# A change to a kernel

A Trainium2 kernel in raw Bass. Each change is traced through the code before it is run; then its result is given, and at the end why.

## The inputs

From the reference program:

~~~python
kernel_name = 'mk_decoder_postln_d2_seqx_r8_9d69ae'
~~~

The reference program's inputs, by name, type and shape:

~~~text
x: float32 [8, 256, 128]
ctx_768: float32 [8, 1601, 96]
mask_BxS2_bk0: bool [8, 1601]
L0_attn_Wq: float32 [128, 128]
L0_attn_Wk: float32 [128, 128]
L0_attn_Wv: float32 [128, 128]
L0_attn_Wo: float32 [128, 128]
L0_xattn_Wq: float32 [128, 128]
L0_xattn_bq: float32 [128]
L0_xattn_Wk: float32 [96, 128]
L0_xattn_bk: float32 [128]
L0_xattn_Wv: float32 [96, 128]
L0_xattn_bv: float32 [128]
L0_ffn_gate_w: float32 [32, 128]
L0_ffn_gate_bias: float32 [32]
L0_ffn_w_gate: float32 [32, 64, 128]
L0_ffn_w_up: float32 [32, 64, 128]
L0_ffn_w_down: float32 [32, 128, 64]
L0_ffn_sh_gate: float32 [128, 128]
L0_ffn_sh_up: float32 [128, 128]
L0_ffn_sh_down: float32 [128, 128]
L1_attn_W_q: float32 [128, 128]
L1_attn_b_q: float32 [128]
L1_attn_W_k: float32 [128, 128]
L1_attn_b_k: float32 [128]
L1_attn_W_v: float32 [128, 128]
L1_attn_b_v: float32 [128]
L1_attn_W_o: float32 [128, 128]
L1_attn_b_o: float32 [128]
L1_attn_rel_k_table: float32 [5, 8]
L1_attn_rel_v_table: float32 [5, 8]
L1_xattn_Wq: float32 [768, 128]
L1_xattn_bq: float32 [768]
L1_xattn_Wk: float32 [768, 96]
L1_xattn_bk: float32 [768]
L1_xattn_Wv: float32 [768, 96]
L1_xattn_bv: float32 [768]
L1_xattn_Wo: float32 [128, 768]
L1_xattn_bo: float32 [128]
L1_ffn_gate_W: float32 [8, 128]
L1_ffn_expert_W: float32 [8, 128, 128]
L1_ffn_out_W: float32 [128, 128]
~~~

## The kernel

This version passes the check below. Parts that the changes do not touch are left out, as marked.

~~~python
from contextlib import ExitStack
import concourse.bass as bass
from concourse import mybir
F32 = mybir.dt.float32
F16 = mybir.dt.float16
BF16 = mybir.dt.bfloat16
I32 = mybir.dt.int32
U8 = mybir.dt.uint8
ALU = mybir.AluOpType
ACT = mybir.ActivationFunctionType
AX = mybir.AxisListType
P = 128
NB, SEQ, D = 8, 256, 128
QT = SEQ // P
CTX, DC = 1601, 96
NK = (CTX + P - 1) // P
LASTK = CTX - (NK - 1) * P
NH, HD = 16, 8
HALF = NH // 2
XH, XD = 12, 64
KE = DC + 3
SHIFT = DC
# ... lines 23 to 29 left out
NPAIR = (NK + 1) // 2
class Count:
    def __init__(self, sem, per):
        self.sem, self.per = sem, per
    def at(self, b, n):
        assert 1 <= n <= self.per, (n, self.per)
        return b.n * self.per + n
class Batch:
    def __init__(self, n, odd):
        self.n, self.odd = n, odd
    def plus(self, k):
        return Batch(self.n + k, (self.odd + k) % 2)
    def known(self, *which):
        return isinstance(self.n, int) and self.n in which
    def next_head(self, h):
        if h < XH:
            return self, h
        return (None, None) if self.known(NB - 1) else (self.plus(1), h - XH)
def weave(front, stream, weights, n_stream):
    total, done, b = sum(weights), 0, 0
    for w in weights:
        while (2 * b + 1) * total <= (2 * done + w) * n_stream and b < n_stream:
            next(stream)
            b += 1
        next(front)
        done += w
    while b < n_stream:
        next(stream)
        b += 1
def spans(n, *runs):
    out = [w for count, w in runs[:-1] for _ in range(count)]
    return out + [runs[-1][1]] * (n - len(out))
def chain(*parts):
    for p in parts:
        yield from p
def counted(pieces, n):
    taken = 0
    for p in pieces:
        taken += 1
        yield
# ... lines 70 to 75 stand in the diff
PART_BANK = [4, 0, 0, 4, 0, 4]
STEPS = (110, 119, 316, 48, 39)
SLOT = 32
GROUPS = NH // 4
LANES = P // SLOT
SHIFT_UNIT = 16.0
UP = 64.0
def key_block(g):
    if g < 8:
        return 0, [4 * (2 * (g // 4) + n) + g % 4 for n in range(2)]
    return 1, [4 * n + g - 8 for n in range(4)]
def row_block(g):
    if g < 4:
        return 0, [4 * n + g for n in range(4)]
    return 1, [4 * (2 * ((g - 4) // 4) + n) + (g - 4) % 4 for n in range(2)]
def decoder_kernel(nc, d, out, dve_steps):
    ctx = ExitStack()
    with ctx:
        def sb(name, shape, dt=F32):
            return ctx.enter_context(nc.sbuf_tensor(name, shape, dt))
        def count(name, per=1):
            return Count(ctx.enter_context(nc.semaphore(name)), per)
# ... lines 98 to 108 left out
        cx_hl = sb("cx_hl", [KE, 2 * CTX], F16)
        cx_tok = sb("cx_tok", [P, 2 * NK * (DC + 1)], F16)
# ... lines 111 to 114 left out
        def const(name, home=None, at=0):
# ... lines 116 to 120 left out
            early = ("ident", "rope", "tri", "corner", "xcol", "w0v", "w0o")
            (first_loads if name in early else up_loads if name in ("wg", "wu") else late if name == "wd" else loads).append((t, src))
            return t
        ident = const("ident")
# ... lines 125 to 127 left out
        before = const("before")
# ... lines 129 to 140 left out
        r1v = const("r1v", flat(xp[:]), XH * DC)
# ... lines 142 to 183 left out
        g_mat = sb("g_mat", [DC + 1, 1 + XH, D + 1])
# ... lines 185 to 191 left out
        class Side:
            def __init__(self, c):
# ... lines 194 to 198 left out
                self.nri = sb("nri" + c, [P, QT], I32)
                self.xmax = sb("xmax" + c, [P, QT, 4])
                self.xneg = sb("xneg" + c, [P, QT], F16)
                self.xo = sb("xo" + c, [DC + 1, SEQ])
                self.xr = sb("xr" + c, [P, QT])
        front, cross = Side("_f"), Side("_x")
        carrier = sb("carrier", [P, 1])
        qk_h = sb("qk_h", [P, 2, SEQ], F16)
        qk_l = sb("qk_l", [P, 2, SEQ], F16)
        slots = sb("slots", [P, 2, GROUPS, SEQ], F16)
        qs, ks = slots[:, 0, :, :], slots[:, 1, :, :]
        smax = sb("smax", [P, QT, NH])
        nms = sb("nms", [P, QT, NH, SLOT], F16)
        nm = nms[:, :, :, 0]
        rden = sb("rden", [P, SEQ])
        ot = sb("ot", [P, SEQ])
        tok1 = sb("tok1", [P, QT, 2, D])
        near = sb("near", [P, QT, 2, NH])
        prod = sb("prod", [P, QT, 2, D])
        esum = sb("esum", [P, QT, NH])
        wnear = sb("wnear", [P, QT, 2, 2, HALF * HD])
# ... lines 220 to 226 stand in the diff
        raw_tok = sb("raw_tok", [P, NK, DC + 1])
        for c, hl, tt_ in zip(contexts, (sb("c0_hl", [KE, 2 * CTX], F16), cx_hl), (sb("c0_tok", [P, 2 * NK * (DC + 1)], F16), cx_tok)):
            c.h, c.l = hl[:, 0:CTX], hl[0:DC, CTX:]
            c_tiles = tt_[:].rearrange("p (a c) -> p a c", c=DC + 1)
            c.tok_h, c.tok_l = c_tiles[:, 0:NK, :], c_tiles[:, NK:, :]
        xp_l = sb("xp_l", [P, 3, 2 * SEQ], F16)
        x0q_h = sb("x0q_h", [KE, 1, SEQ], F16)
        x0q_l = sb("x0q_l", [KE, 1, SEQ], F16)
        sg = sb("sg", [P, QT, NE])
        sc = sb("sc", [P, QT, NE])
        g2 = sb("g2", [P, 2, QT * NG, 2])
        g1 = sb("g1", [P, 6, QT, NG])
        gr = sb("gr", [P, 3, QT, NG, NG])
        msk = sb("msk", [P, QT, NE])
        rep = sb("rep", [P, QT, NE])
        v8 = sb("v8", [P, QT, 8])
        comb = sb("comb", [P, QT, NE])
        wsum = sb("wsum", [P, QT])
        combt = sb("combt", [NE, SEQ])
        combm = sb("combm", [NE, SEQ], BF16)
# ... lines 247 to 261 left out
        ps = ctx.enter_context(nc.psum_tensor("ps", [P, 8, 512], F32))
        def bank(i, rows=P, c0=0, n=512):
            return ps[0:rows, i, c0:c0 + n]
# ... lines 265 to 278 left out
        def xp_high(n, k_, c0, w):
            return xp[0:k_, n % 3, :].bitcast(BF16)[:, 2 * c0 + 1:2 * (c0 + w):2]
# ... lines 281 to 318 left out
        sa_y = both("sa_y", 1)
        sa_r = both("sa_r", 1)
        sa_ne = count("sa_ne")
        sa_nx = count("sa_nx")
        sa_w = count("sa_w")
        c_hi = count("c_hi")
        c_ext = count("c_ext")
        c_lo = count("c_lo")
        tok_hi = count("tok_hi")
        tok_lo = count("tok_lo")
        def heads_(name, per):
            return [count(f"{name}0", per), count(f"{name}1", per * XH)]
        xa_q = heads_("xa_q", 1)
        xa_qh = heads_("xa_qh", 1)
        xa_ql = heads_("xa_ql", 1)
        xa_x = [count("xa_x0", 8), count("xa_x1", 7 * XH)]
        xa_xd = [count("xa_xd0", 8), count("xa_xd1", 7 * XH)]
        xa_nm = heads_("xa_nm", 1)
        xa_mr = heads_("xa_mr", 1)
        xa_mc = heads_("xa_mc", 1)
        xa_s = heads_("xa_s", NPAIR)
# ... lines 340 to 345 stand in the diff
        up_hi = ctx.enter_context(nc.semaphore("up_hi"))
        up_lo = ctx.enter_context(nc.semaphore("up_lo"))
        up_made = ctx.enter_context(nc.semaphore("up_made"))
        loaded_up = ctx.enter_context(nc.semaphore("loaded_up"))
        me_xh = count("me_xh")
        me_xl = count("me_xl")
        me_l = count("me_l")
        me_t = count("me_t")
        me_c = count("me_c")
        me_ct = count("me_ct")
        me_c3 = count("me_c3")
        me_gu = count("me_gu", EC + 1)
        me_tn = count("me_tn", EC + 1)
        me_cb = count("me_cb", EC // 2)
        me_cc = count("me_cc", EC // 2)
        me_h = count("me_h", EC + 1)
        me_d = count("me_d")
        me_yt = count("me_yt")
        me_y = count("me_y")
        ff_l = count("ff_l")
        ff_d = count("ff_d")
# ... lines 367 to 371 left out
        def run(eng, sublayer, begin=lambda part, i=None: None):
# ... lines 373 to 376 left out
            def fronts(b, stream, n, *parts):
                weave(chain(*(part(k, b.plus(-2) if k == 5 else b) for k in parts)), stream, weights(*parts), n)
# ... lines 379 to 387 left out
            with eng.Fori(2, NB, 2) as i:
                begin(2, i)
                for odd in range(2):
                    b = Batch(i + odd, odd)
                    stream = chain(part(6, b.plus(-2)), part(4, b.plus(-1)))
# ... lines 393 to 396 left out
            stream = chain(part(6, last.plus(-1)), part(4, last))
            for _ in range(PIECES[6] + IN_X0):
                next(stream)
            fronts(last.plus(1), stream, PIECES[4] - IN_X0, 5)
# ... lines 401 to 413 left out
        PIECES = [SA + QUOTIENTS + NORM, 17 + NORM, EC + 4 + ROUTING + EC // 4 + NORM, SA + QUOTIENTS + NORM, CUT * NPAIR, 2 + FFN + NORM,
                  (XH - CUT) * NPAIR, 10, LOADING + 2 * XH + 4, 2 + NORM]
        TOTAL = XH * NPAIR
        @block.sync
        def _(sp):
# ... lines 419 to 425 left out
            def load_context(b):
                if not b.known(0):
                    sp.wait_ge(c_lo.sem, c_lo.at(b.plus(-1), 1))
                    sp.wait_ge(c_ext.sem, c_ext.at(b.plus(-1), 1))
                sp.dma_start(ct32[0:DC, :], d["ctxT"][at_(b)].rearrange("a c k -> (a c) k")).then_inc(ct_in.sem, 16)
                sp.dma_start(mrow_u8[DC + 2:DC + 3, :], d["mask"][at_(b), :]).then_inc(ct_in.sem, 16)
            def load_tokens(b):
                if not b.known(0):
                    sp.wait_ge(tok_lo.sem, tok_lo.at(b.plus(-1), 1))
                sp.dma_start(raw_tok[:, 0:NK - 1, 0:DC],
                             d["ctx"][at_(b), 0:(NK - 1) * P, :].rearrange("a (t p) c -> p (a t) c", p=P)).then_inc(tok_in.sem, 16)
                sp.dma_start(raw_tok[0:LASTK, NK - 1, 0:DC],
                             d["ctx"][at_(b), (NK - 1) * P:CTX, :].rearrange("a k c -> (a k) c")).then_inc(tok_in.sem, 16)
# ... lines 439 to 441 left out
            def following(b):
                sp.wait_ge(xs_ready[1].sem, xs_ready[1].at(b, 1))
                load_x(b.plus(1))
                load_context(b.plus(1))
                load_tokens(b.plus(1))
# ... lines 447 to 462 left out
            store(last.plus(-2))
            store(last.plus(-1))
# ... lines 465 to 467 left out
        def _(pe):
# ... lines 469 to 471 left out
            def folding(_):
# ... lines 473 to 484 left out
                for h in range(XH):
                    if h >= 2:
                        pe.wait_ge(unfolded, 2 * (1 + XH) + h - 1)
                    mm(bank(2 + h % 2, DC, 0, D), x1wv[:, h, :], x1wo[:, h, :], start=True, stop=True)
                    mm(ps[DC:DC + 1, 2 + h % 2, 0:D], x1b[:, 2, h:h + 1], x1wo[:, h, :], start=True, stop=True,
# ... lines 490 to 498 left out
            def transposes(b, n):
# ... lines 500 to 503 left out
                for t in range(QT):
                    m = nc.tensor.transpose(bank(4 if n == 4 else 5, P, t * P, P), source[n][:, t, :], ident)
                m.then_inc(tr_ready[n].sem, 1)
            def self_attention(b, i):
                xt = front.xt
# ... lines 509 to 511 left out
                if i == 0 and not b.known(0):
                    pe.wait_ge(sa_r[1].sem, sa_r[1].at(b.plus(-1), 1))
# ... lines 514 to 558 left out
                for g in range(0, 12, 2):
                    for n in (g, g + 1):
                        if n >= 3:
                            pe.wait_ge(sa_xd[i].sem, sa_xd[i].at(b, n - 2))
                        elif i == 1 and n:
# ... lines 564 to 595 left out
                def scores(pair):
                    for g in pair:
# ... lines 598 to 601 left out
                        kt, heads = key_block(g)
                        o = tiles(bank(6 + g % 2), SEQ)[:, :, 0:P + i] if kt == 0 else tiles(bank(6 + g % 2))
                        rule = trib[:, 2 * i, 0:o.shape[2]]
                        mm(o, identb[:], rule.unsqueeze(1).to_broadcast([P, len(heads), rule.shape[1]]), start=True, stop=False, skip_group_check=True)
                    for k in range(len(heads)):
                        for g in pair:
                            kt, heads = key_block(g)
                            w = SEQ if kt == 0 else P
                            h = heads[k]
                            rows = slice(SLOT * (h % LANES), SLOT * (h % LANES + 1))
                            m = mm(tiles(bank(6 + g % 2), w)[:, k, :], ks[rows, h // LANES, kt * P:(kt + 1) * P], qs[rows, h // LANES, SEQ - w:],
# ... lines 613 to 615 left out
                def values(g):
                    pe.wait_ge(sa_l[i].sem, sa_l[i].at(b, g + 1))
                    kt, heads = key_block(g)
                    n = SEQ if kt == 0 else P
                    for k, h in enumerate(heads):
                        o = bank(5, P, (h // HALF) * SEQ + SEQ - n, n)
                        high, cols = pr_high(g)[:, k * n:(k + 1) * n], slice(k * n, (k + 1) * n)
                        mm(o, value_of(v_h, kt, h), high, start=(g == 0 and k == 0), stop=False, skip_group_check=True)
                        mm(o, value_of(v_l, kt, h), high, start=False, stop=False, skip_group_check=True)
                        m = mm(o, value_of(v_h, kt, h), pr_l[:, g % 4, cols], start=False, stop=(kt == 1), skip_group_check=True)
# ... lines 626 to 634 left out
                if i == 1:
                    pe.wait_ge(sa_w.sem, sa_w.at(b, 1))
                    for f in range(2):
                        for t in range(QT):
                            m = mm(bank(5, P, f * SEQ + t * P, P), wnear[:, t, f, :, :].rearrange("p a n -> p (a n)"),
                                   ident, start=False, stop=True, skip_group_check=True)
# ... lines 641 to 650 left out
            def context_attention(b):
# ... lines 652 to 655 left out
                mm(bank(6, KE, 0, SEQ), a_mat[:, 0, :], front.xt[:, 1:1 + SEQ], start=True, stop=True).then_inc(xa_q[0].sem, 1)
# ... lines 657 to 669 left out
                for t in range(QT):
                    m = mm(bank(5, 1, t * P, P), front.xneg[:, t:t + 1], ident16[:], start=(t == 0), stop=True, skip_group_check=True)
                m.then_inc(xa_mr[0].sem, 1)
                yield
                def values(p):
                    pe.wait_ge(xa_l[0].sem, xa_l[0].at(b, p + 1))
                    for j, (kt, k_) in enumerate(pair_tiles(p)):
                        o, cols = bank(5, DC + 1, 0, SEQ), slice(j * SEQ, (j + 1) * SEQ)
                        mm(o, c.tok_h[0:k_, kt, :], pr_high(p)[0:k_, cols], start=(kt == 0), stop=False, skip_group_check=True)
                        mm(o, c.tok_l[0:k_, kt, :], pr_high(p)[0:k_, cols], start=False, stop=False, skip_group_check=True)
                        m = mm(o, c.tok_h[0:k_, kt, :], pr_l[0:k_, p % 4, cols], start=False, stop=(kt == NK - 1), skip_group_check=True)
                    if p == NPAIR - 1:
                        m.then_inc(xa_pv[0].sem, 1)
# ... lines 683 to 685 left out
                for p in range(NPAIR):
                    if p >= 2:
                        pe.wait_ge(xa_e[0].sem, xa_e[0].at(b, p - 1))
                    for j, (kt, k_) in enumerate(pair_tiles(p)):
                        o = bank(6 + p % 2, k_, j * SEQ, SEQ)
                        cols = slice(kt * P, kt * P + k_)
                        mm(o, c.h[:, cols], x0q_h[:, 0, :], start=(j == 0), stop=False, skip_group_check=True)
                        mm(o, c.h[:, cols], x0q_l[:, 0, :], start=False, stop=False, skip_group_check=True)
                        m = mm(o, c.l[:, cols], x0q_h[0:DC, 0, :], start=False, stop=True, skip_group_check=True)
                    m.then_inc(xa_s[0].sem, 1)
# ... lines 696 to 698 left out
                values(NPAIR - 2)
                values(NPAIR - 1)
                yield
                pe.wait_ge(xa_o[0].sem, xa_o[0].at(b, 1))
                for t in range(QT):
                    m = mm(ps[:, 6, t * 256:t * 256 + D + 1], front.xo[:, t * P:(t + 1) * P], g_mat[:, 0, :],
                           start=(t == 0), stop=True, skip_group_check=True)
                m.then_inc(xa_f[0].sem, 1)
# ... lines 707 to 709 left out
            def project(b, h):
                mm(bank(4, KE, 0, SEQ), a_mat[:, 1 + h, :], cross.xt[:, 1:1 + SEQ], start=True, stop=True, skip_group_check=True).then_inc(xa_q[1].sem, 1)
            def part_max(b, h, q):
                t, (k0, n) = q // 3, PARTS[q % 3]
                mm(bank(PART_BANK[q], P, 0, n), xq_h[:, h, t * P:(t + 1) * P], contexts[b.odd].h[:, k0:k0 + n], start=True, stop=True).then_inc(xa_x[1].sem, 1)
            def rest_max(b, h, opens):
                k0, n = REST
                for t in range(QT):
                    m = mm(ps[:, 0, t * 256 + D + 1:t * 256 + D + 1 + n], xq_h[:, h, t * P:(t + 1) * P], contexts[b.odd].h[:, k0:k0 + n],
                           start=opens and t == 0, stop=True, skip_group_check=True)
                m.then_inc(xa_x[1].sem, 1)
            def max_row(b, h, opens=True):
                pe.wait_ge(xa_nm[1].sem, xa_nm[1].at(b, h + 1))
                for t in range(QT):
                    m = mm(bank(4, 1, SEQ + t * P, P), cross.xneg[:, t:t + 1], ident16[:], start=opens and t == 0, stop=True, skip_group_check=True)
                m.then_inc(xa_mr[1].sem, 1)
            def scores(b, h, p):
                c, n = contexts[b.odd], NPAIR * h + p
                if p == 0:
                    pe.wait_ge(xa_mc[1].sem, xa_mc[1].at(b, h + 1))
                if n >= 2:
# ... lines 731 to 737 stand in the diff
                    mm(o, c.h[:, cols], xq_l[:, h, :], start=False, stop=False, skip_group_check=True)
                    m = mm(o, c.l[:, cols], xq_h[0:DC, h, :], start=False, stop=True, skip_group_check=True)
                m.then_inc(xa_s[1].sem, 1)
            def values(b, h, p):
# ... lines 742 to 758 stand in the diff
                else:
                    pe.wait_ge(xa_a[1].sem, xa_a[1].at(b, h))
                if h is not None:
                    pe.wait_ge(xa_o[1].sem, xa_o[1].at(b, h + 1))
                    for t in range(QT):
                        m = mm(ps[:, 0, t * 256:t * 256 + D + 1], cross.xo[:, t * P:(t + 1) * P], g_mat[:, 1 + h, :],
                               start=(t == 0), stop=True, skip_group_check=True)
                    m.then_inc(xa_f[1].sem, 1)
                if bn is not None:
                    rest_max(bn, hn, h is None)
            def stream_part(b, h, q):
                if q == 0 and h > 0:
                    pe.wait_ge(xa_xd[1].sem, xa_xd[1].at(b, 7 * (h - 1) + 6))
                elif q == 0 and not b.known(0):
                    pe.wait_ge(xa_xd[1].sem, xa_xd[1].at(b.plus(-1), 7 * (XH - 1) + 6))
                elif q == 1:
                    if h >= 3:
                        pe.wait_ge(xa_a[1].sem, xa_a[1].at(b, h - 2))
                    elif not b.known(0):
                        pe.wait_ge(xa_a[1].sem, xa_a[1].at(b.plus(-1), XH + h - 2))
                    if h > 0:
                        pe.wait_ge(xa_xd[1].sem, xa_xd[1].at(b, 7 * h))
                    elif not b.known(0):
                        pe.wait_ge(xa_xd[1].sem, xa_xd[1].at(b.plus(-1), 7 * XH))
                elif q == 3:
# ... lines 784 to 788 left out
                elif q:
# ... lines 790 to 812 left out
                for q in range(2):
                    stream_part(b, 1, q)
                yield
            def cross_steps(b, h_from, h_to):
                for h in range(h_from, h_to):
                    for p in range(NPAIR):
                        n = NPAIR * h + p
                        joins = h == CUT and not b.known(NB - 1)
                        for ahead, q in STREAM_PARTS[p]:
                            bn, hn = b.next_head(h + ahead)
                            if bn is not None:
                                if joins and p == 5:
                                    pe.wait_ge(xt_ready[4].sem, xt_ready[4].at(b.plus(1), 1))
                                stream_part(bn, hn, q)
                        bn, hn = b.next_head(h + 1)
                        if p == 6 and bn is not None:
                            b2, h2_ = b.next_head(h + 2)
                            if b2 is not None:
                                pe.wait_ge(xa_xd[1].sem, xa_xd[1].at(b2, 7 * h2_ + 1))
                            b3, h3 = b.next_head(h + 3)
                            if b3 is not None:
# ... lines 834 to 839 stand in the diff
                        if n >= 2:
                            values(b, *divmod(n - 2, NPAIR))
                        elif not b.known(0):
                            values(b.plus(-1), *divmod(TOTAL + n - 2, NPAIR))
                        if p == 4:
                            prev = (b, h - 1) if h > 0 else (b.plus(-1), XH - 1) if not b.known(0) else (b, None)
                            if prev[1] is not None or bn is not None:
                                output_and_rest(*prev, bn, hn)
                        yield
# ... lines 849 to 854 stand in the diff
                for _ in range(NORM):
                    yield
            def experts(b):
                if not b.known(0, 1):
                    pe.wait_ge(ff_r.sem, ff_r.at(b.plus(-2), 1))
                transposes(b, 2)
                yield
                pe.wait_ge(xt_ready[2].sem, xt_ready[2].at(b, 1))
                for t in range(QT):
                    m = mm(bank(7, P, t * NE, NE), front.xt[:, 1 + t * P:1 + (t + 1) * P], gw, start=(t == 0), stop=True, skip_group_check=True)
                m.then_inc(me_l.sem, 1)
                def up(c):
                    if c >= 2:
                        pe.wait_ge(me_h.sem, me_h.at(b, c - 1))
                    for k, (high, low) in enumerate(((wg_h, wg_l), (wu_h, wu_l))):
                        o = bank(6 + c % 2, P, k * SEQ, SEQ)
                        mm(o, high[:, c, :], xe_h, start=(k == 0), stop=False, skip_group_check=True)
                        mm(o, high[:, c, :], xe_l, start=False, stop=False, skip_group_check=True)
                        m = mm(o, low[:, c, :], xe_h, start=False, stop=True, skip_group_check=True)
                    m.then_inc(me_gu.sem, 1)
                def weights(k):
# ... lines 876 to 886 left out
                if b.known(0):
# ... lines 888 to 894 left out
                for t in range(QT):
                    m = nc.tensor.transpose(bank(7, NE, t * P, P), comb[:, t, :], ident)
# ... lines 897 to 913 left out
                for t in range(QT):
                    m = nc.tensor.transpose(bank(6, P, t * P, P), yt[:, t * P:(t + 1) * P], ident)
# ... lines 916 to 918 left out
            def last_ffn(b):
                transposes(b, 5)
                yield
                if b.known(NB - 2):
                    pe.wait_ge(sa_r[1].sem, sa_r[1].at(b.plus(1), 1))
                elif b.known(NB - 1):
                    pe.wait_ge(ff_r.sem, ff_r.at(b.plus(-1), 1))
                else:
                    pe.wait_ge(xa_a[0].sem, xa_a[0].at(b.plus(2), 1))
                pe.wait_ge(xt_ready[5].sem, xt_ready[5].at(b, 1))
                for t in range(QT):
                    xx = front.xt[:, 1 + t * P:1 + (t + 1) * P]
# ... lines 931 to 941 left out
        def _(act):
            fn = nc.scalar.activation
            def stream(b, n):
                act.wait_ge(tr_ready[n].sem, tr_ready[n].at(b, 1))
                side, bk = (cross, 4) if n == 4 else (front, 5)
                nc.scalar.copy(side.xt[:, 1:1 + SEQ], bank(bk, P, 0, SEQ)).then_inc(xt_ready[n].sem, 1)
            def normalise(b, n, side, res):
                for piece in range(NORM - 1):
                    if b.known(0) and n == 1 and piece == 0:
                        split_up(0)
                    if b.known(0) and n == 2 and piece == 0:
# ... lines 953 to 957 left out
                y = side.nri[:].bitcast(F32)
                for t in range(QT):
                    m = fn(source[n][:, t, :], res[:, t, :], ACT.Identity, bias=side.nr[:, 1, t:t + 1], scale=y[:, t:t + 1])
                m.then_inc(xs_ready[n].sem, 1)
                yield
            def self_attention(b, i):
                stream(b, 3 * i)
                yield
                if i == 0:
                    act.wait_ge(sa_tok[0].sem, sa_tok[0].at(b, 1))
                    for t in range(QT):
                        for f in range(2):
                            m = nc.scalar.copy(value_slots(v_h, t, f, 0), bank(5, P, t * P + f * HALF * HD, HALF * HD).rearrange("p (h c) -> p h c", c=HD))
                    m.then_inc(sa_v[0].sem, 1)
                    act.wait_ge(sa_qk.sem, sa_qk.at(b, 1))
                    nc.scalar.copy(qk_h[:], qk[:, 0:2, :]).then_inc(sa_hi[0].sem, 1)
# ... lines 974 to 980 left out
                for n in range(4):
                    act.wait_ge(sa_sp[i].sem, sa_sp[i].at(b, n + 1))
                    to, bk = slots[:, n // 2, 2 * (n % 2):2 * (n % 2) + 2, :].rearrange("p g n -> p (g n)"), bank((6, 7, 5, 6)[n])
                    if n < 2:
                        nc.scalar.copy(to, bk).then_inc(sa_sc[i].sem, 1)
                    else:
                        fn(to, bk, ACT.Identity, bias=ones16[:, 0:1]).then_inc(sa_sc[i].sem, 1)
# ... lines 988 to 1007 left out
                yield from normalise(b, 3 * i + 1, front, front.res[0])
            def context_high(b):
                c = contexts[b.odd]
                if not b.known(0, 1):
                    act.wait_ge(xa_s[1].sem, xa_s[1].at(b.plus(-2), TOTAL))
                elif b.known(1):
                    act.wait_ge(folded, 2 * XH + 3)
                act.wait_ge(ct_in.sem, ct_in.at(b, 32))
                fn(c.h[DC:KE, :], mrow_u8[DC:KE, :], ACT.Identity, bias=xcol[DC:KE, 1:2], scale=xcol[DC:KE, 0:1]).then_inc(c_ext.sem, 1)
                nc.scalar.copy(c.h[0:DC, :], ct32[0:DC, :]).then_inc(c_hi.sem, 1)
            def tokens_high(b):
                c = contexts[b.odd]
                act.wait_ge(tok_in.sem, tok_in.at(b, 32))
                if not b.known(0, 1):
                    act.wait_ge(xa_pv[1].sem, xa_pv[1].at(b.plus(-2), XH))
                nc.scalar.copy(c.tok_h[:, 0:NK - 1, :], raw_tok[:, 0:NK - 1, :])
                nc.scalar.copy(c.tok_h[0:LASTK, NK - 1, :], raw_tok[0:LASTK, NK - 1, :]).then_inc(tok_hi.sem, 1)
            def row(b, i, h):
                act.wait_ge(xa_mr[i].sem, xa_mr[i].at(b, h + 1))
                q_high = x0q_h if i == 0 else xq_h
                nc.scalar.copy(q_high[SHIFT:SHIFT + 1, h, :], bank(5, 1, 0, SEQ) if i == 0 else bank(4, 1, SEQ, SEQ)).then_inc(xa_mc[i].sem, 1)
            def query(b, i, h):
                act.wait_ge(xa_q[i].sem, xa_q[i].at(b, h + 1))
                q_high, bk, u = (x0q_h, 6, 0) if i == 0 else (xq_h, 4, 1 + h)
                fn(q_high[:, h, :], bank(bk, KE, 0, SEQ), ACT.Identity, bias=a_c[:, u:u + 1]).then_inc(xa_qh[i].sem, 1)
# ... lines 1033 to 1049 stand in the diff
                yield
                query(b, 0, 0)
                yield
                for piece in range(5):
                    if piece == TOKENS_AT:
                        tokens_high(b)
                    if b.known(0) and piece == TOKENS_AT + 1:
                        store_up(0)
                        split_up(1)
                    yield
                row(b, 0, 0)
                yield
# ... lines 1062 to 1068 stand in the diff
            def cross_start(b):
                stream(b, 4)
                yield
                for h in range(3):
                    query(b, 1, h)
                    yield
                for _ in range(4):
                    yield
                row(b, 1, 0)
                yield
                yield
            def cross_steps(b, h_from, h_to):
                norm = None if b.known(0) else normalise(b.plus(-1), 5, cross, cross.res[b.plus(-1).odd])
                for h in range(h_from, h_to):
                    for p in range(NPAIR):
                        bn, hn = b.next_head(h + 1)
                        if p == 6 and bn is not None:
                            row(bn, 1, hn)
                            b3, h3 = b.next_head(h + 3)
                            if b3 is not None:
                                query(b3, 1, h3)
                        exps(b, 1, h, p)
# ... lines 1091 to 1104 stand in the diff
            def split_up(k):
                w = (wg, wu)[k]
                act.wait_ge(loaded_up, 16 * len(up_loads))
                if k:
                    act.wait_ge(up_made, k)
                fn(up_high, flat(w), ACT.Copy, scale=UP)
                fn(flat(w), flat(w), ACT.Copy, scale=UP).then_inc(up_hi, 1)
            def store_up(k):
                both_ = flat((wg, wu)[k]).bitcast(F16)
                act.wait_ge(up_lo, k + 1)
                nc.scalar.copy(both_[:, 0:NUP], up_high)
                nc.scalar.copy(both_[:, NUP:NUP + NLOW], up_low)
                nc.scalar.copy(both_[:, NUP + NLOW:], up_end).then_inc(up_made, 1)
            def experts(b):
                stream(b, 2)
                nc.scalar.copy(xe_h, bank(5, P, 0, SEQ)).then_inc(me_xh.sem, 1)
                yield
                act.wait_ge(me_l.sem, me_l.at(b, 1))
                fn(sg[:].rearrange("p t n -> p (t n)"), bank(7, P, 0, QT * NE), ACT.Tanh, scale=0.5).then_inc(me_t.sem, 1)
                for _ in range(1 + ROUTING):
                    yield
# ... lines 1126 to 1135 left out
                nc.scalar.copy(yt, bank(5, P, 0, SEQ)).then_inc(me_yt.sem, 1)
                yield
                yield from normalise(b, 3, front, front.res[0])
            def last_ffn(b):
# ... lines 1140 to 1145 left out
                yield from normalise(b, 6, front, front.res[0])
# ... lines 1147 to 1153 left out
        def _(pool):
# ... lines 1155 to 1176 left out
            def context_attention(b):
                c = contexts[b.odd]
                for piece in range(8):
                    if b.known(0) and piece == 0:
# ... lines 1181 to 1183 left out
                    if 1 <= piece < 5:
                        k0, n = CHUNKS[piece - 1]
                        m = sub(c.l[:, k0:k0 + n], ct32[0:DC, k0:k0 + n], c.h[0:DC, k0:k0 + n])
                        if piece == 4:
                            m.then_inc(c_lo.sem, 1)
                    if piece == 5:
                        pool.wait_ge(tok_hi.sem, tok_hi.at(b, 1))
                    if 5 <= piece < 8:
                        tiles_ = slice(4 * (piece - 5), 4 * (piece - 4))
                        sub(c.tok_l[:, tiles_, :], raw_tok[:, tiles_, :], c.tok_h[:, tiles_, :])
                    if piece == 7:
                        sub(c.tok_l[0:LASTK, NK - 1, :], raw_tok[0:LASTK, NK - 1, :], c.tok_h[0:LASTK, NK - 1, :]).then_inc(tok_lo.sem, 1)
                    if b.known(0) and piece == 7:
                        split_low(1)
                    yield
                for p in range(NPAIR):
                    w, k_ = (2 * SEQ, P) if p < NPAIR - 1 else (SEQ, LASTK)
                    pool.wait_ge(xa_e[0].sem, xa_e[0].at(b, p + 1))
                    sub(pr_l[0:k_, p % 4, 0:w], pr[0:k_, p % 4, 0:w], pr_high(p)[0:k_, 0:w]).then_inc(xa_l[0].sem, 1)
                    yield
                for _ in range(2 + NORM):
# ... lines 1205 to 1211 stand in the diff
            run(pool, lambda n, b: [lambda: attention_low(b, 0), lambda: context_attention(b), lambda: idle(2), lambda: attention_low(b, 1),
                                 lambda: cross_steps(b, 0, CUT), lambda: idle(5), lambda: cross_steps(b, CUT, XH), lambda: idle(7),
                                 lambda: idle(8), lambda: idle(9)][n]())
        @block.vector
        def _(dve):
            v = nc.vector
            tt, ts, stt, red = v.tensor_tensor, v.tensor_scalar, v.scalar_tensor_tensor, v.tensor_reduce
            v.memset(xk_e, 0.0).then_inc(dve_self, 1)
            v.memset(x0k_e[:], 0.0).then_inc(dve_self, 1)
            v.memset(g_mat[:, :, D:D + 1], 0.0).then_inc(dve_self, 1)
            v.memset(mrow_u8[DC:DC + 2, :], 0.0).then_inc(dve_self, 1)
            v.memset(front.xt[:, 0:1], 0.0)
            v.memset(raw_tok[:, :, DC:DC + 1], 1.0)
            v.memset(vm[:], 0.0).then_inc(dve_self, 1)
            v.memset(nms[:], 0.0).then_inc(dve_self, 1)
            v.memset(spread_h[:], 0.0).then_inc(dve_self, 1)
            v.memset(spread_l[:], 0.0).then_inc(dve_self, 1)
            v.memset(trib[:], 0.0).then_inc(dve_self, 1)
            dve.wait_ge(dve_self, 9)
            v.memset(g_mat[DC:DC + 1, :, D:D + 1], 1.0)
            for t in range(QT):
# ... lines 1233 to 1235 left out
            for dst, src in ((identb[:], ident), (ident16[:], ident)):
# ... lines 1237 to 1240 left out
            ts(trib[:, 2, P:P + 1], ident[:, P - 1:P], -1e30, None, ALU.mult)
            ts(trib[:, 3, 0:1], ident[:, 0:1], -1e30, None, ALU.mult)
            heads_of = ident.rearrange("p (h c) -> p h c", c=HD)
# ... lines 1244 to 1246 left out
            red(ones16[:], ident[:, 0:P:SLOT], AX.X, ALU.add).then_inc(dve_self, 1)
            dve.wait_ge(dve_self, 10)
            ts(ones16[:], ones16[:], SHIFT_UNIT, None, ALU.mult).then_inc(made, 1)
            def folding(_):
# ... lines 1251 to 1264 left out
                v.tensor_copy(xk_e[:, :, 0:DC], x1wk[:]).then_inc(made, 1)
                v.tensor_copy(xk_e[:, :, DC + 1], x1b[:, 1, :]).then_inc(made, 1)
                v.tensor_copy(x0k_e[:, 0:DC], x0wk[:]).then_inc(made, 1)
                v.tensor_copy(x0k_e[:, DC + 1:DC + 2], x0b[:, 1:2]).then_inc(made, 1)
# ... lines 1269 to 1276 left out
                for h in range(XH):
                    dve.wait_ge(folded, 1 + XH + h + 1)
                    v.tensor_copy(g_mat[:, 1 + h, 0:D], bank(2 + h % 2, DC + 1, 0, D)).then_inc(unfolded, 1)
# ... lines 1280 to 1303 left out
            def normalise(b, n, side, res):
                st6, mv, nr, nri, xs = side.st6, side.mv, side.nr, side.nri, source[n]
# ... lines 1306 to 1331 left out
            def self_attention(b, i):
                res, xs = front.res[0], source[3 * i]
# ... lines 1334 to 1354 left out
                else:
                    def token(t):
                        bk = 5 if t == 0 else 7
                        tt(tok[:, t, :, :].rearrange("p a n -> p (a n)"), bank(bk, P, 0, 3 * D), bias0[:].rearrange("p a n -> p (a n)"), ALU.add)
                        step(tt(v32[:], bank(bk, P, 2 * D, D), vfar[:], ALU.add))
# ... lines 1360 to 1369 left out
                    def shifted(t):
                        bk = 5
                        tt(tok1[:, t, :, :].rearrange("p a n -> p (a n)"), bank(bk, P, 0, 2 * D), bias1[:].rearrange("p a n -> p (a n)"), ALU.add).then_inc(sa_v[1].sem, 1)
# ... lines 1373 to 1458 left out
                yield from normalise(b, 3 * i + 1, front, res)
            def reduce_chunk(b, q):
                dve.wait_ge(xa_x[0].sem, xa_x[0].at(b, q + 1))
                red(front.xmax[:, q // 4, q % 4:q % 4 + 1], bank(5 + q % 3, P, 0, CHUNKS[q % 4][1]), AX.X, ALU.max).then_inc(xa_xd[0].sem, 1)
            def reduce_part(b, h, q):
# ... lines 1464 to 1467 left out
                elif q == 0 and not b.known(0):
                    dve.wait_ge(xa_nm[1].sem, xa_nm[1].at(b.plus(-1), XH))
                red(cross.xmax[:, t, c:c + 1], bank(PART_BANK[q], P, 0, PARTS[c][1]), AX.X, ALU.max).then_inc(xa_xd[1].sem, 1)
            def reduce_rest(b, h):
                dve.wait_ge(xa_x[1].sem, xa_x[1].at(b, 7 * h + 7))
                rest = ps[:, 0, :].rearrange("p (t n) -> p t n", n=256)[:, :, D + 1:D + 1 + REST[1]]
                red(cross.xmax[:, :, 3], rest, AX.X, ALU.max).then_inc(xa_xd[1].sem, 1)
            def highest(b, i, h):
                side = (front, cross)[i]
# ... lines 1477 to 1479 left out
                elif i == 1 and not b.known(0):
                    dve.wait_ge(xa_mr[1].sem, xa_mr[1].at(b.plus(-1), XH))
                red(side.xneg[:], side.xmax[:], AX.X, ALU.max, negate=True).then_inc(xa_nm[i].sem, 1)
            def query_low(b, i, h):
                q_high, q_low, bk, u = (x0q_h, x0q_l, 6, 0) if i == 0 else (xq_h, xq_l, 4, 1 + h)
                dve.wait_ge(xa_qh[i].sem, xa_qh[i].at(b, h + 1))
                stt(q_low[:, h, :], bank(bk, KE, 0, SEQ), a_c[:, u:u + 1], q_high[:, h, :], ALU.add, ALU.subtract).then_inc(xa_ql[i].sem, 1)
            def add(b, i, h):
                side, res, b_y = (front, front.res[0], 6) if i == 0 else (cross, cross.res[b.odd], 0)
                dve.wait_ge(xa_f[i].sem, xa_f[i].at(b, h + 1))
                step(v.reciprocal(side.xr[:], ps[:, b_y, :].rearrange("p (t n) -> p t n", n=256)[:, :, D]))
                settle()
                for t in range(QT):
                    m = stt(res[:, t, :], ps[:, b_y, t * 256:t * 256 + D], side.xr[:, t:t + 1],
                            source[1][:, t, :] if i == 0 else res[:, t, :], ALU.mult, ALU.add)
                m.then_inc(xa_a[i].sem, 1)
            def residual(b):
                dve.wait_ge(xs_ready[4].sem, xs_ready[4].at(b, 1))
                if not b.known(0, 1):
                    dve.wait_ge(xs_ready[5].sem, xs_ready[5].at(b.plus(-2), 1))
                step(tt(cross.res[b.odd][:], source[4][:], x1bo.unsqueeze(1).to_broadcast([P, QT, D]), ALU.add))
            def last_norm(b):
                dve.wait_ge(xa_a[1].sem, xa_a[1].at(b, XH))
                yield from normalise(b, 5, cross, cross.res[b.odd])
            def context_attention(b):
# ... lines 1505 to 1514 left out
                for _ in range(NPAIR + 1):
# ... lines 1516 to 1519 left out
                yield from normalise(b, 2, front, front.res[0])
# ... lines 1521 to 1537 left out
            def cross_steps(b, h_from, h_to):
                norm = None
                for h in range(h_from, h_to):
                    for p in range(NPAIR):
# ... lines 1542 to 1549 left out
                        if norm is not None and NPAIR * h + p < 5 + NORM:
# ... lines 1551 to 1553 left out
                        elif p == 4 and not b.known(0):
                            add(b.plus(-1), 1, XH - 1)
                            norm = last_norm(b.plus(-1))
                        if h == CUT and p == 4 and not b.known(NB - 1):
                            residual(b.plus(1))
# ... lines 1559 to 1567 left out
            def experts(b):
                res, xs = front.res[0], source[2]
# ... lines 1570 to 1674 left out
                yield from normalise(b, 3, front, res)
            def last_ffn(b):
                res, xs = front.res[0], xst
# ... lines 1678 to 1710 left out
                yield from normalise(b, 6, front, res)
# ... lines 1712 to 1716 left out
def shape_constants():
    import numpy as np
    f = np.float32
    c = {"ident": np.eye(P, dtype=f)}
# ... lines 1721 to 1736 left out
    c["before"] = np.broadcast_to((j < g).astype(f), (P, NG, NG)).copy()
# ... lines 1738 to 1743 left out
    xcol[DC:DC + 2, 1] = 1
    xcol[DC + 2, 0] = -BIG
    xcol[DC + 2, 3] = BIG
    c["xcol"] = xcol
    return c
def layouts(a):
# ... lines 1750 to 1761 left out
    bq, bk = a["L1_attn_b_q"], a["L1_attn_b_k"]
    rk, rv = a["L1_attn_rel_k_table"], a["L1_attn_rel_v_table"]
    twice = lambda x: [np.tile(x[:64], 2), np.tile(x[64:], 2)]
    c["w1bqk"] = np.stack(twice(bq) + twice(bk) + [np.tile(rk[0], P // HD)], 1)
    c["w1tok"] = np.concatenate([a["L1_attn_W_q"], a["L1_attn_W_k"], a["L1_attn_W_v"]], 1)
    c["b1tok"] = rows(np.stack([bq, bk, a["L1_attn_b_v"]]))
# ... lines 1768 to 1807 left out
~~~

## The check

Each version is built for the chip and then run in the instruction-level simulator with its race detector on. The run must end, and the outputs must be finite and agree with the reference within bounds. A version can fail by a data race, a semaphore race, a deadlock, NaN or inf, wrong values, a read of memory that it has not written, or a refusal by the build. The simulator fills memory that was never written with NaN and refuses most reads of bytes that still belong to an earlier tile. The race detector takes semaphore waits and drains, with what follows from them, as order. Queue order serves between TensorE's matmuls and transposes, except in the row-tile case below; on another engine it does not order a compute instruction's write after an earlier compute instruction's read, whatever the distance. It also counts as data races, when nothing orders them, two engines on one PSUM bank and 32-partition quadrant, reads included; two matmuls from different row tiles of one tiling mode into one bank and quadrant; and two Pool instructions in which different Q7 cores both read or both write the same 16 partitions, the cores being counted from each operand's start partition. A wait on an engine's compute instruction covers its earlier compute instructions. Most reads of SBUF or PSUM bytes last written under another tensor's name are refused, padding included.

## Change 1, to the kernel above

~~~diff
--- before.py
+++ after.py
@@ -70,6 +70,8 @@
     assert taken == n, (taken, n)
 def pair_tiles(p):
     return [(kt, P if kt < NK - 1 else LASTK) for kt in (2 * p, 2 * p + 1) if kt < NK]
+SINGLE = 3
+CROSS_TILES = [[(NK - 1, LASTK)] if p == SINGLE else [(2 * (p - (p > SINGLE)) + j, P) for j in range(2)] for p in range(NPAIR)]
 PARTS = [(0, 512), (512, 512), (1024, 512)]
 REST = (1536, 65)
 STREAM_PARTS = [[(1, 2)], [(1, 3)], [(1, 4)], [(1, 5)], [], [(2, 0)], [(2, 1)]]
@@ -220,7 +222,8 @@
         pr_l = sb("pr_l", [P, 4, 2 * SEQ], F16)
         v32 = sb("v32", [P, D])
         ct32 = sb("ct32", [P, CTX])
-        mrow_u8 = sb("mrow_u8", [P, CTX], U8)
+        mrow_u8 = ct32[:].bitcast(U8)[:, 0:CTX]
+        oq = sb("oq", [P, QT * (DC + 1)])
         class Context:
             pass
         contexts = [Context(), Context()]
@@ -340,6 +343,8 @@
         xa_e = heads_("xa_e", NPAIR)
         xa_l = heads_("xa_l", NPAIR)
         xa_pv = heads_("xa_pv", 1)
+        xa_oq = heads_("xa_oq", 1)
+        xa_tr = heads_("xa_tr", 1)
         xa_o = heads_("xa_o", 1)
         xa_f = heads_("xa_f", 1)
         xa_a = heads_("xa_a", 1)
@@ -731,7 +736,11 @@
                     pe.wait_ge(xa_e[1].sem, xa_e[1].at(b, n - 1))
                 elif not b.known(0):
                     pe.wait_ge(xa_e[1].sem, xa_e[1].at(b.plus(-1), TOTAL - 1 + n))
-                for j, (kt, k_) in enumerate(pair_tiles(p)):
+                if p == SINGLE + 2 and h > 0:
+                    pe.wait_ge(xa_o[1].sem, xa_o[1].at(b, h))
+                elif p == SINGLE + 2 and not b.known(0):
+                    pe.wait_ge(xa_o[1].sem, xa_o[1].at(b.plus(-1), XH))
+                for j, (kt, k_) in enumerate(CROSS_TILES[p]):
                     o = bank(1 + n % 2, k_, j * SEQ, SEQ)
                     cols = slice(kt * P, kt * P + k_)
                     mm(o, c.h[:, cols], xq_h[:, h, :], start=(j == 0), stop=False, skip_group_check=True)
@@ -742,17 +751,23 @@
                 c, n = contexts[b.odd], NPAIR * h + p
                 pe.wait_ge(xa_l[1].sem, xa_l[1].at(b, n + 1))
                 if p == 0 and h > 0:
-                    pe.wait_ge(xa_o[1].sem, xa_o[1].at(b, h))
+                    pe.wait_ge(xa_oq[1].sem, xa_oq[1].at(b, h))
                 elif p == 0 and not b.known(0):
-                    pe.wait_ge(xa_o[1].sem, xa_o[1].at(b.plus(-1), XH))
-                for j, (kt, k_) in enumerate(pair_tiles(p)):
-                    o = bank(3, DC + 1, 0, SEQ)
-                    mm(o, c.tok_h[0:k_, kt, :], xp_high(n, k_, j * SEQ, SEQ), start=(kt == 0), stop=False, skip_group_check=True)
-                    mm(o, c.tok_l[0:k_, kt, :], xp_high(n, k_, j * SEQ, SEQ), start=False, stop=False, skip_group_check=True)
-                    m = mm(o, c.tok_h[0:k_, kt, :], xp_l[0:k_, n % 3, j * SEQ:(j + 1) * SEQ], start=False, stop=(kt == NK - 1),
-                           skip_group_check=True)
-                if p == NPAIR - 1:
+                    pe.wait_ge(xa_oq[1].sem, xa_oq[1].at(b.plus(-1), XH))
+                ends = [p == 0, p == NPAIR - 1]
+                for j, (kt, k_) in enumerate(CROSS_TILES[p]):
+                    for t in range(QT):
+                        o, q0 = bank(3, P, t * (DC + 1), DC + 1), j * SEQ + t * P
+                        mm(o, xp_high(n, k_, q0, P), c.tok_h[0:k_, kt, :], start=ends[0] and j == 0 and t == 0, stop=False, skip_group_check=True)
+                        mm(o, xp_high(n, k_, q0, P), c.tok_l[0:k_, kt, :], start=False, stop=False, skip_group_check=True)
+                        m = mm(o, xp_l[0:k_, n % 3, q0:q0 + P], c.tok_h[0:k_, kt, :], start=False, stop=ends[1] and j == 1, skip_group_check=True)
+                if ends[1]:
                     m.then_inc(xa_pv[1].sem, 1)
+            def turn(b, h, n):
+                pe.wait_ge(xa_oq[1].sem, xa_oq[1].at(b, h + 1))
+                for t in range(QT):
+                    m = nc.tensor.transpose(bank(1 + n % 2, DC + 1, SEQ + t * P, P), oq[:, t * (DC + 1):(t + 1) * (DC + 1)], ident)
+                m.then_inc(xa_tr[1].sem, 1)
             def output_and_rest(b, h, bn, hn):
                 if bn is not None:
                     pe.wait_ge(xa_xd[1].sem, xa_xd[1].at(bn, 7 * hn + 5))
@@ -834,6 +849,10 @@
                                 project(b3, h3)
                             max_row(bn, hn, b3 is None)
                         scores(b, h, p)
+                        if p == SINGLE and h > 0:
+                            turn(b, h - 1, n)
+                        elif p == SINGLE and not b.known(0):
+                            turn(b.plus(-1), XH - 1, n)
                         if joins and p == 4:
                             pe.wait_ge(xa_xd[1].sem, xa_xd[1].at(b, 7 * (h + 1) + 6))
                             transposes(b.plus(1), 4)
@@ -849,6 +868,7 @@
             def cross_end(b):
                 values(b, XH - 1, NPAIR - 2)
                 values(b, XH - 1, NPAIR - 1)
+                turn(b, XH - 1, TOTAL)
                 yield
                 output_and_rest(b, XH - 1, None, None)
                 yield
@@ -1033,17 +1053,22 @@
             def exps(b, i, h, p):
                 n = NPAIR * h + p
                 act.wait_ge(xa_s[i].sem, xa_s[i].at(b, n + 1))
-                w, k_ = (2 * SEQ, P) if p < NPAIR - 1 else (SEQ, LASTK)
+                w, k_ = (2 * SEQ, P) if p != (NPAIR - 1, SINGLE)[i] else (SEQ, LASTK)
                 first_bank, scale = (6, 1.0) if i == 0 else (1, XD ** -0.5)
                 fn(xp_slot(i, n)[0:k_, 0:w], bank(first_bank + n % 2, k_, 0, w), ACT.Exp, scale=scale).then_inc(xa_e[i].sem, 1)
-            def sums(b, i, h):
-                act.wait_ge(xa_pv[i].sem, xa_pv[i].at(b, h + 1))
+            def sums(b):
+                act.wait_ge(xa_pv[0].sem, xa_pv[0].at(b, 1))
+                nc.scalar.copy(front.xo[:], bank(5, DC + 1, 0, SEQ)).then_inc(xa_o[0].sem, 1)
+            def gathered(b, h):
+                act.wait_ge(xa_pv[1].sem, xa_pv[1].at(b, h + 1))
+                nc.scalar.copy(oq[:], bank(3, P, 0, QT * (DC + 1))).then_inc(xa_oq[1].sem, 1)
+            def turned(b, h, n):
+                act.wait_ge(xa_tr[1].sem, xa_tr[1].at(b, h + 1))
                 if h > 0:
-                    act.wait_ge(xa_f[i].sem, xa_f[i].at(b, h))
-                elif i == 1 and not b.known(0):
+                    act.wait_ge(xa_f[1].sem, xa_f[1].at(b, h))
+                elif not b.known(0):
                     act.wait_ge(xa_f[1].sem, xa_f[1].at(b.plus(-1), XH))
-                side, bk = (front, 5) if i == 0 else (cross, 3)
-                nc.scalar.copy(side.xo[:], bank(bk, DC + 1, 0, SEQ)).then_inc(xa_o[i].sem, 1)
+                nc.scalar.copy(cross.xo[:], bank(1 + n % 2, DC + 1, SEQ, SEQ)).then_inc(xa_o[1].sem, 1)
             def context_attention(b):
                 stream(b, 1)
                 context_high(b)
@@ -1062,7 +1087,7 @@
                 for p in range(NPAIR):
                     exps(b, 0, 0, p)
                     yield
-                sums(b, 0, 0)
+                sums(b)
                 yield
                 yield
                 yield from normalise(b, 2, front, front.res[0])
@@ -1091,14 +1116,19 @@
                         if not b.known(0) and 5 <= NPAIR * h + p < 5 + NORM:
                             next(norm)
                         if p == 1 and h > 0:
-                            sums(b, 1, h - 1)
+                            gathered(b, h - 1)
                         elif p == 1 and not b.known(0):
-                            sums(b.plus(-1), 1, XH - 1)
+                            gathered(b.plus(-1), XH - 1)
+                        if p == SINGLE and h > 0:
+                            turned(b, h - 1, NPAIR * h + p)
+                        elif p == SINGLE and not b.known(0):
+                            turned(b.plus(-1), XH - 1, NPAIR * h + p)
                         if h == CUT and p == 4 and not b.known(NB - 1):
                             stream(b.plus(1), 4)
                         yield
             def cross_end(b):
-                sums(b, 1, XH - 1)
+                gathered(b, XH - 1)
+                turned(b, XH - 1, TOTAL)
                 yield
                 yield
                 yield from normalise(b, 5, cross, cross.res[b.odd])
@@ -1205,7 +1235,7 @@
                     yield
             def cross_steps(b, h_from, h_to):
                 for n in range(h_from * NPAIR, h_to * NPAIR):
-                    w, k_ = (2 * SEQ, P) if n % NPAIR < NPAIR - 1 else (SEQ, LASTK)
+                    w, k_ = (2 * SEQ, P) if n % NPAIR != SINGLE else (SEQ, LASTK)
                     pool.wait_ge(xa_e[1].sem, xa_e[1].at(b, n + 1))
                     sub(xp_l[0:k_, n % 3, 0:w], xp_slot(1, n)[0:k_, 0:w], xp_high(n, k_, 0, w)).then_inc(xa_l[1].sem, 1)
                     yield
~~~

### Trace

1. Hunks in order.
   - Module: `SINGLE = 3` and `CROSS_TILES` give a new tile order for the layer with XH heads.
   - SBUF: `mrow_u8` becomes a U8 view of `ct32`. New `oq` is [128, 194] F32.
   - Semaphores: `xa_oq` and `xa_tr`.
   - PE `scores`: a wait on `xa_o[1]` at p == 5, and `CROSS_TILES`, on banks 1 and 2.
   - PE `values`: operands swapped, output in bank 3 as [128, 2*97], waiting on `xa_oq`.
   - PE `turn`: fp32 transposes of `oq` into bank 1 + n % 2, columns 256 to 511.
   - PE `cross_steps` and `cross_end`: calls of `turn`.
   - ACT: `exps` widths; `sums` split into `sums`, `gathered` and `turned`; their calls.
   - Pool `cross_steps`: width by SINGLE.

2. Tile order. NK = 13, NPAIR = 7, LASTK = 1601 - 1536 = 65. `CROSS_TILES` is p = 0: 0,1; p = 1: 2,3; p = 2: 4,5; p = 3: (12, 65); p = 4: 2*3 = 6,7; p = 5: 8,9; p = 6: 10,11. Every tile appears once. `exps` uses `(NPAIR - 1, SINGLE)[i]`, so i = 0 narrows at 6 and i = 1 at 3. Pool narrows at `n % NPAIR` equal to 3. PE, ACT and Pool agree on width 256 and 65 rows there, so no unwritten part of `xp` or `xp_l` is read.

3. `mrow_u8`. `ct32[:]` as U8 is [128, 6404], cut to 1601 bytes. The mask DMA writes partition 98, the memset partitions 96 and 97, and the context DMA `ct32[0:DC, :]` partitions 0 to 95. Those are disjoint, and the Exp-side read `mrow_u8[DC:KE, :]` covers 96 to 98, all written under the name `ct32`. Is a reload safe? `load_context` waits on `c_lo` and `c_ext` of the preceding batch, and `c_ext` belongs to the reader of those rows. That holds. SBUF changes by 776 bytes added for `oq` and 1601 removed for the mask, so space does not grow.

4. `values` into bank 3. Stationary `xp_high(n, k_, q0, P)` is [k_, 128] BF16 with step 2; moving `c.tok_h[0:k_, kt, :]` is [k_, 97] F16. Output is [128, 97], and both halves end at column 194, inside 512. For p = 0, j = 0, t = 0 the start flag clears the bank over all four quadrants. The t = 1 matmul has start False on cleared bits, so it overwrites, as the Trainium skill's PSUM page gives for disjoint columns. Later ones accumulate. The stop flag falls at p = 6, j = 1. The two F16/BF16 dtypes are the ones already paired, only exchanged. Column 96 of the token tile is the ones column, so each query gets its sum there.

5. Handover of bank 3. At h = 1, n = 8 (p = 1) PE issues `values(b, 0, 6)`, which raises `xa_pv[1]` to 1. ACT at p = 1 runs `gathered(b, 0)`, waiting for 1, copies bank 3 into `oq` and raises `xa_oq` to 1. At n = 9 (p = 2) PE issues `values(b, 1, 0)`, which waits for `xa_oq` 1 before it clears bank 3. Ordered. For h = 0 of a later batch, `at(b.plus(-1), XH)` is the same pattern.

6. Is `oq` overwritten while PE reads it? `gathered(b, 1)` waits for `xa_pv` 2, raised by `values(b, 1, 6)`, which is behind `turn(b, 0, 10)` in the PE queue. A wait on an engine's compute instruction covers its earlier compute instructions. Closed.

7. Reuse of the transposed half. `turn(b, 0, 10)` writes bank 1 + 10 % 2 = 1. `turned` reads that half and raises `xa_o` to 1. The next scores there are n = 12, p = 5, where the added wait `xa_o[1].at(b, h)` is for 1. n = 11 uses bank 2. `turned` also waits for `xa_f` of the head before, which protects `cross.xo`. Output at p = 4 waits for `xa_o` of h-1, raised by ACT at p = 3, so no cycle shows.

8. Does anything else touch bank 1 while the transposes write it? At h = 1, p = 3 the PE order is `scores(b, h, p)`, then `turn(b, h - 1, n)`. `scores` writes bank 1, rows 0:65, columns 0:256, and its last matmul does `m.then_inc(xa_s[1].sem, 1)`, making the value 11. The transposes come after that increment, into `bank(1 + n % 2, DC + 1, SEQ + t * P, P)`: the same bank 1, rows 0:97, columns 256 to 511.
   On ACT, `exps(b, 1, 1, 3)` does `act.wait_ge(xa_s[i].sem, xa_s[i].at(b, n + 1))`, for 11, and then reads `bank(first_bank + n % 2, k_, 0, w)`: bank 1, rows 0:65, columns 0:256. It may start as soon as the score matmul completes.

9. Is there an order between this Exp and the transposes? In the forward direction, `turn` waits only for `xa_oq` 1. That comes from `gathered` at ACT p = 1, which is before the p = 3 Exp in ACT's queue, so it says nothing about that Exp. The slot wait in `scores` at n = 10 is `xa_e` for n - 1 = 9, meaning the Exp of n = 8. In the other direction, Exp n = 10 waits only for `xa_s`, raised before the transposes. `xa_tr` is waited for in `turned`, after the Exp. So neither is ordered with the other.
   Disjoint columns do not help: the PSUM page of the Trainium skill states that two engines on one bank and 32-partition quadrant collide even at different addresses. Rows 0:65 touch quadrants 0 to 2, and rows 0:97 touch 0 to 3.

10. Could the surrounding code order them indirectly? The complete bodies of `exps`, `turn` and `gathered` are in the diff, and the calls stand next to each other: ACT runs `exps(b, 1, h, p)` then `gathered` or `turned`. Contrast bank 4: PE issues `project` then `max_row`, and ACT takes `row` (behind `xa_mr`) before `query`, so its read of the projection falls after the row matmuls. At p = 3 the reading order is the opposite, Exp first.

11. `cross_end`. `turn(b, XH - 1, 84)` uses bank 1 and waits for `xa_oq` XH, raised by an ACT instruction after all the Exps. That one is ordered. The fault is confined to the in-loop turns, first met at batch 0, head 1.

12. Weighing. Tile coverage, flags, `oq` reuse, the mask view and semaphore counts close. The pair in steps 8 and 9, the PE transposes against the ACT Exp on one PSUM bank, is unordered on every schedule, and the detector counts it as a data race whatever columns are used. The forecast is a data race at that bank, first at n = 10 of batch 0.

Verdict before the run: it fails with a data race (chance of passing: 5 in 100).

### Result

The version failed with a data race.

~~~text
PsumBankConflict: PSUM bank conflict (core 0): Activation READ(ps) and the earlier PE WRITE(ps) both use PSUM bank 1, partitions 0-31, and nothing orders them: the earlier instruction is PE instruction #1139 and engine Activation is only synchronized with PE instructions through #1137.
Prior Instruction I-1595 :  PE Matmult out=[dt.float32@ps_set+896:[[4096, 97], [1, 128]]] in=[dt.float32@c_ident_set:[[128, 128], [1, 128]], dt.float32@oq_set+97:[[194, 128], [1, 97]]] start_tensor_calc=True stop_tensor_calc=True is_transpose=True tile_size=(128, 128) tile_position=(0, 0)  update:S[xa_tr1]++1
Current Instruction I-12308 : ACT Activation wait:S[xa_s1]>=11 out=[dt.float32@xp_set+512:[[1536, 65], [1, 256]]] in=[dt.float32@ps_set+512:[[4096, 65], [1, 256]], 0, 0.125, 0] func=ActivationFunctionType.Exp  update:S[xa_e1]++1
~~~

## Trying a fix

Steps 8 and 9 found this. Instruction #1139 is the second transpose of `turn(b, 0, 10)`; the Exp, waiting for `xa_s1` 11, is synchronized only through #1137, the last score matmul. Issuing `turn` before `scores` puts both transposes behind that increment, without another wait.

~~~diff
--- before.py
+++ after.py
@@ -849,9 +849,9 @@
                                 project(b3, h3)
                             max_row(bn, hn, b3 is None)
-                        scores(b, h, p)
                         if p == SINGLE and h > 0:
                             turn(b, h - 1, n)
                         elif p == SINGLE and not b.known(0):
                             turn(b.plus(-1), XH - 1, n)
+                        scores(b, h, p)
                         if joins and p == 4:
                             pe.wait_ge(xa_xd[1].sem, xa_xd[1].at(b, 7 * (h + 1) + 6))
~~~

The Exp's wait now covers the transposes. `xa_oq` comes from `gathered` at p = 1, behind the Exp that last read the same bank, so the earlier transposes are ordered too. The scores' start flag clears written-bits over the transposed half but not its data; the paired transposes already rely on that. No wait or count is added, so a new deadlock is unlikely. A fault in later batches, hidden by the early stop, is the main risk. Chance of passing: 85 in 100.

The patched version passed the check.

The run confirms that the Exp's wait covers both transposes once `turn` precedes `scores`, and no second fault showed; the patched version was not run on a chip. The patch cures the race. The try's words "behind that increment" have the order reversed: both transposes now come ahead of the increment, and so the Exp's wait covers them. The forecast's bit-clearing over the transposed half holds for quadrants 0 to 2 only, since those scores write rows 0:65; row 96 keeps its bits. Only the barred overlap of Exp and transposes goes; `cross_end` needs no mending.

## Why change 1 failed

The rule is the one in the PSUM page of the Trainium skill: two engines must be ordered per bank and 32-partition quadrant, not per column. Before the change, in the printed lines of the cross layer's step loop, only the score matmuls wrote banks 1 and 2, and the `xa_s[1]` increment sat on the last of each step's matmuls. The next write there waited for `xa_e[1]`. A chip can go wrong here too: the page gives `PSUM_COLLISION` and wrong read data when the accesses overlap.

The trace in hindsight. Steps 8 and 9 decided it, from printed lines, and they hold. Step 3 is false where it says "the Exp-side read `mrow_u8[DC:KE, :]`": that read is `ACT.Identity` in `context_high`; its closure on `c_ext` and `c_lo` stands. The patched version keeps the tile order, the mask view and the `oq` handover, so steps 2, 5 and 6 serve it too. Step 7 still matters: the scores at n = 12 need the order that `xa_o` gives, and the output at p = 4 already waits for it.

To carry over. When new TensorE writes are appended to a PSUM bank after the matmul whose semaphore releases another engine's read of that bank, check that either the reader's wait covers the new writes too or the new writes wait for that read to end. Disjoint columns in a shared quadrant do not separate them.
